# A change to a kernel

A Trainium2 kernel in Tile for eight cores. Each change is traced through the code before it is run; then its result is given, and at the end why.

## The inputs

From the reference program:

~~~python
kernel_name = 'mk_cond_seq_d1_seqx_r4_5a38b0'
_drawn_inputs = setup_float32
def setup_float32(seed: int=0):
    np.random.seed(seed)
    _w = jnp.asarray
    def _rec_inputs():
        import jax
        import jax.numpy as jnp
        _rk = jax.random.key(0)
        x = -0.0003929 + 0.9999 * jax.random.normal(jax.random.fold_in(_rk, 1), (16, 256, 256), jnp.float32)
        _lenS = 256 - jax.random.randint(jax.random.fold_in(_rk, 7), (16,), 0, max(1, 256 // 4) + 1, jnp.int32)
        _lenS2 = 256 - jax.random.randint(jax.random.fold_in(_rk, 8), (16,), 0, max(1, 256 // 4) + 1, jnp.int32)
        cond_256 = -0.0209273 + 1.04763 * jax.random.normal(jax.random.fold_in(_rk, 11), (16, 64), jnp.float32)
        return (x, cond_256)
    x, cond_256 = _rec_inputs()
    def _L0_cond_setup():
        import jax, jax.numpy as jnp
        import numpy as np
        EPS = 1e-06
        def act_quant(x):
            scale = 127.0 / jnp.clip(jnp.max(jnp.abs(x), axis=-1, keepdims=True), 1e-05, None)
            return jnp.clip(jnp.round(x * scale), -128.0, 127.0) / scale
        def weight_quant(w):
            scale = 1.0 / jnp.clip(jnp.mean(jnp.abs(w)), 1e-05, None)
            return jnp.clip(jnp.round(w * scale), -1.0, 1.0) / scale
        key = jax.random.key(0)
        k0, k1, k2, k3, k4 = jax.random.split(key, 5)
        B, S, D, FF, C = (4, 1024, 256, 1024, 64)
        return {'x': jax.random.normal(k0, (B, S, D), jnp.float32), 'cond': jax.random.normal(k1, (B, C), jnp.float32), 'norm_w': jax.random.normal(k2, (D, C), jnp.float32) * 0.02, 'up_w': jax.random.normal(k3, (2 * FF, D), jnp.float32) * 0.02, 'down_w': jax.random.normal(k4, (D, FF), jnp.float32) * 0.02}
    _L0_cond_all = _L0_cond_setup()
    _L0_cond_in = {k: v for k, v in _L0_cond_all.items() if k in ('norm_w', 'up_w', 'down_w')}
    del _L0_cond_all
    return {'x': x, 'cond_256': cond_256, 'L0_cond_norm_w': _L0_cond_in['norm_w'], 'L0_cond_up_w': _L0_cond_in['up_w'], 'L0_cond_down_w': _L0_cond_in['down_w']}
def setup_float32(seed=0):
    import zlib
    import numpy as np
    out = dict(_drawn_inputs(seed))
    spreads = {}
    factors = {'cond_256': 8.0, 'L0_cond_norm_w': 8.0}
    for name, (base, spread) in spreads.items():
        noise = np.random.default_rng([zlib.crc32(name.encode()), seed]).standard_normal(out[name].shape)
        drawn = base * np.exp(spread * noise) if base else spread * noise
        out[name] = jnp.asarray(drawn.astype(out[name].dtype))
    for name, factor in factors.items():
        out[name] = (out[name] * factor).astype(out[name].dtype)
    return out
def setup_inputs():
    return {k: jnp.asarray(v).astype(jnp.bfloat16) for k, v in setup_float32(0).items()}
~~~

## The kernel

This version passes the check below.

~~~python
import contextlib
import concourse.bass as bass
import concourse.tile as tile
from concourse import mybir
from concourse.libnrt import PhysicalAddress, logical_to_physical_core_id
from concourse.masks import make_identity
from concourse.replica_groups import get_dma_mask_from_physical
BF16 = mybir.dt.bfloat16
FP16 = mybir.dt.float16
FP32 = mybir.dt.float32
ACT = mybir.ActivationFunctionType
ALU = mybir.AluOpType
AX = mybir.AxisListType
CORES = 8
NT = 4
OFF = 1536.0
def input_shard_spec():
    eight = ("core_a", "core_b", "hbm")
    return {"x": (eight, None, None), "cond_256": (eight, None)}
def kernel(tc, ins, outs):
    nc = tc.nc
    E = mybir.EngineType
    x, cond = ins["x"], ins["cond_256"]
    norm_w, up_w, down_w = ins["L0_cond_norm_w"], ins["L0_cond_up_w"], ins["L0_cond_down_w"]
    out_v = outs[0][:, :, :].rearrange("(r b) (p k) d -> b k p r d", r=CORES, p=128)
    with (
        tc.sbuf_pool(name="const", bufs=1) as cp,
        tc.sbuf_pool(name="work", bufs=1) as wp,
        tc.psum_pool(name="pt", bufs=2) as pt,
        tc.psum_pool(name="pu", bufs=4) as pu,
        tc.psum_pool(name="py", bufs=2) as py,
        contextlib.ExitStack() as stack,
    ):
        def const(name, shape, dt=FP32):
            return cp.tile([128] + shape, dt, name=name)
        groups = [((1, 4), (4, 8))] * (NT - 1) + [((1, 4), (4, 6), (6, 8))]
        slot = {(j, g): i for i, (j, g) in enumerate((j, g) for j in range(NT) for g in groups[j])}
        recv = {
            (j, (lo, hi)): const(f"recv{j}{lo}", [hi - lo, 256], BF16) for j, (lo, hi) in slot
        }
        shared = {key: r[:] for key, r in recv.items()}
        own = [const(f"own{b}", [2, 256], BF16) for b in range(2)]
        out_sb = [own[j // 2][:, j % 2, :] for j in range(NT)]
        x_sb = const("x_sb", [2, 2, 256], BF16)
        nw_sb = const("nw_sb", [2, 64], BF16)
        cd_sb = const("cd_sb", [2, 64], BF16)
        upT = {f0: const(f"upT{f0}", [2, 512], BF16) for f0 in (0, 4, 8, 12)}
        dnT = const("dnT", [8, 256], BF16)
        zero = const("zero", [512], BF16)
        id_b = const("id_b", [128], BF16)
        ones = const("ones", [128])
        nhalf = const("nhalf", [1])
        noff = const("noff", [1])
        warm = const("warm", [1])
        prod = const("prod", [64])
        sc = {(dt, b): const(f"sc{dt}{b}", [1]) for dt in range(2) for b in range(2)}
        hT = {(dt, b): const(f"hT{dt}{b}", [2, 128], BF16) for dt in range(2) for b in range(2)}
        ssq = [const(f"ssq{j}", [1]) for j in range(NT)]
        junk = const("junk", [256], BF16)
        ms = [const(f"ms{j}", [1]) for j in range(NT)]
        rstd = [const(f"rstd{j}", [2]) for j in range(2)]
        fl2 = [const(f"fl{b}", [2]) for b in range(2)]
        fl = [fl2[j // 2][:, j % 2 : j % 2 + 1] for j in range(NT)]
        cap = [const(f"cap{j}", [1]) for j in range(NT)]
        vs = {(3, 0): const("vs30", [512])}
        asum = const("asum", [1])
        absw = [const(f"absw{h}", [4, 256], BF16) for h in range(2)]
        ones_b = const("ones_b", [1], BF16)
        mean = const("mean", [1])
        wsc = const("wsc", [1])
        ta = [const(f"ta{h}", [4, 256], FP16) for h in range(2)]
        wqT = [const(f"wqT{h}", [4, 256], FP16) for h in range(2)]
        id_h = const("id_h", [128], FP16)
        cut = (2, 3)
        hq = [const(f"hq{j}", [1025 + (j in cut)], BF16) for j in range(NT)]
        sq = [const(f"sq{j}", [1]) for j in range(NT)]
        qo = [const(f"qo{j}", [1024], FP16) for j in range(NT)]
        bm = [const(f"bm{j}", [1]) for j in range(NT)]
        rb = [const(f"rb{j}", [1]) for j in range(NT)]
        u2 = [const(f"u{b}", [2]) for b in range(2)]
        u = [u2[j // 2][:, j % 2 : j % 2 + 1] for j in range(NT)]
        rr = [const(f"rr{j}", [1]) for j in range(2)]
        dx = [const(f"dx{j}", [128], BF16) for j in range(2)]
        inv = [const(f"inv{j}", [1]) for j in range(NT)]
        qT = [[const(f"qT{j}{h}", [4, 128], FP16) for h in range(2)] for j in range(NT)]
        psx, pvg, gg, psy = {}, {}, {}, {}
        def load_up(f0):
            nc.sync.dma_start_transpose(upT[f0][:], up_w[f0 * 128 : f0 * 128 + 512, :])
        def load_dn():
            nc.sync.dma_start_transpose(dnT[:], down_w[:, :])
        def warm_mm(n):
            pw = py.tile([128, 512], FP32, name="pw", tag="y")
            for _ in range(n):
                nc.tensor.matmul(pw[:], zero[:, 0:128], zero[:], start=True, stop=True)
        def square(j):
            nc.scalar.activation(
                junk[:], x_sb[:, j // 2, j % 2, :], ACT.Square, accum_out=ssq[j][:]
            )
        in_t = ((2, 0, "g"), (2, 0, "v"), (0, 1, "v"), (1, 1, "v"))
        def up_half(j, ch, which):
            pool, tag = (pt, "t") if (j, ch, which) in in_t else (pu, "u")
            ps = pool.tile([128, 512], FP32, name="p" + which, tag=tag)
            pvg[j, ch, which] = ps
            f0 = 4 * ch + (8 if which == "g" else 0)
            for dt in range(2):
                nc.tensor.matmul(
                    ps[:], hT[dt, j // 2][:, j % 2, :], upT[f0][:, dt, :],
                    start=dt == 0, stop=dt == 1,
                )
        def up_first(which):
            f0 = 8 if which == "g" else 0
            for i in range(2):
                pool, tag = (pu, "u") if which == "g" else (py, "y")
                ps = pool.tile([128, 256], FP32, name="p" + which, tag=tag)
                pvg[0, i, which, 0] = ps
                for dt in range(2):
                    nc.tensor.matmul(
                        ps[:], hT[dt, 0][:, 0, :], upT[f0][:, dt, i * 256 : i * 256 + 256],
                        start=dt == 0, stop=dt == 1,
                    )
        def gelu_first(i):
            g = wp.tile([128, 256], FP32, name="g", tag=f"g00{i}")
            gg[0, i, 0] = g
            nc.scalar.activation(g[:], pvg[0, i, "g", 0][:], ACT.Gelu, scale=rstd[0][:, 0:1])
        def mult_first(i):
            nc.vector.tensor_tensor(
                hq[0][:, i * 256 : i * 256 + 256], pvg[0, i, "v", 0][:], gg[0, i, 0][:], ALU.mult
            )
        def up_mm(j, ch):
            up_half(j, ch, "g")
            up_half(j, ch, "v")
        def gelu(j, ch):
            g = wp.tile([128, 512], vs[j, ch].dtype if (j, ch) in vs else FP32, name="g", tag=f"g{j}{ch}")
            gg[j, ch] = g
            nc.scalar.activation(g[:], pvg[j, ch, "g"][:], ACT.Gelu, scale=rstd[j // 2][:, j % 2 : j % 2 + 1])
        def mult(j, ch):
            v = vs[j, ch] if (j, ch) in vs else pvg[j, ch, "v"]
            nc.vector.tensor_tensor(
                hq[j][:, ch * 512 : (ch + 1) * 512], v[:], gg[j, ch][:], ALU.mult
            )
        def copy_v(j, ch):
            nc.scalar.activation(vs[j, ch][:], pvg[j, ch, "v"][:], ACT.Copy)
        def mult_p(j, ch):
            nc.gpsimd.tensor_tensor(
                hq[j][:, ch * 512 : (ch + 1) * 512], vs[j, ch][:], gg[j, ch][:], ALU.mult
            )
        def absmax(j, ch, part=0):
            width = 256 if j in cut else 512
            with nc.allow_low_precision(reason="a maximum of bf16 values is a bf16 value"):
                nc.vector.tensor_reduce(
                    bm[j][:] if ch else hq[j][:, 1024 + part : 1025 + part],
                    hq[j][:, 512:] if ch else hq[j][:, part * 256 : part * 256 + width],
                    AX.X, ALU.max, apply_absolute_value=True,
                )
        def s_rcp(j):
            nc.vector.reciprocal(rb[j][:], bm[j][:])
        def s_s(j):
            nc.vector.tensor_scalar(sq[j][:], rb[j][:], 127.0, cap[j][:], ALU.mult, ALU.min)
        def s_inv(j):
            nc.vector.scalar_tensor_tensor(
                inv[j][:], bm[j][:], fl[j][:], u[j][:], ALU.max, ALU.mult
            )
        def quant(j, h, eng):
            cols = slice(h * 512, (h + 1) * 512)
            eng.tensor_scalar(qo[j][:, cols], hq[j][:, cols], sq[j][:], OFF, ALU.mult, ALU.add)
        def trans_q(j, h):
            pool, tag = (pt, "t") if j < 2 else (pu, "u")
            pq = pool.tile([128, 4, 128], FP32, name="pq", tag=tag)
            for k in range(4):
                f = h * 4 + k
                nc.tensor.matmul(
                    pq[:, k, :], qo[j][:, f * 128 : (f + 1) * 128], id_h[:],
                    start=True, stop=True,
                )
            return pq
        def evac_a(j, h, pq, lo=0, hi=4):
            nc.scalar.activation(qT[j][h][:, lo:hi, :], pq[:, lo:hi, :], ACT.Copy, bias=-OFF)
        def evac_v(j, h, pq):
            nc.vector.tensor_scalar_add(qT[j][h][:], pq[:], -OFF)
        started = set()
        def y_mm(j, lhsT, rhs, stop):
            if j not in started:
                psy[j] = py.tile([128, 256], FP32, name="ps_y", tag="y")
            nc.tensor.matmul(psy[j][:], lhsT, rhs, start=j not in started, stop=stop)
            started.add(j)
        def y_half(j, h, stop=False, ks=range(4)):
            for k in ks:
                y_mm(j, qT[j][h][:, k, :], wqT[h][:, k, :], stop and k == 3)
        def fin(j):
            nc.vector.scalar_tensor_tensor(
                out_sb[j][:], psy[j][:], inv[j][:], x_sb[:, j // 2, j % 2, :], ALU.mult, ALU.add
            )
        def mk_u(b):
            if b == 0:
                nc.gpsimd.tensor_scalar(u2[b][:], fl2[b][:], wsc[:], 1e5, ALU.mult, ALU.mult)
            else:
                nc.gpsimd.tensor_scalar(
                    u2[b][:], rstd[b][:], mean[:], 1 / 127.0, ALU.mult, ALU.mult
                )
        def s_r(j):
            nc.vector.tensor_tensor(
                rr[j][:].bitcast(BF16)[:, 1:2], sq[j][:], u[j][:], ALU.mult
            )
        def s_rinv(j):
            nc.vector.reciprocal(inv[j][:], rr[j][:])
        def mk_dx(j):
            nc.gpsimd.tensor_scalar(dx[j][:], id_b[:], rr[j][:], 1.0, ALU.mult, ALU.mult)
        def y_x(j, stop=False):
            y_mm(j, dx[j][:], x_sb[:, j // 2, j % 2, :], stop)
        def fin_a(j):
            nc.scalar.activation(out_sb[j][:], psy[j][:], ACT.Copy, scale=inv[j][:])
        def mk_rstd(j):
            nc.vector.tensor_scalar(ms[j][:], ssq[j][:], 1.0 / 256.0, 1e-6, ALU.mult, ALU.add)
            nc.gpsimd.tensor_tensor(rstd[j // 2][:, j % 2 : j % 2 + 1], ms[j][:], nhalf[:], ALU.pow)
        def mk_floor(j):
            nc.gpsimd.tensor_scalar(
                fl[j][:], ms[j][:], rstd[j // 2][:, j % 2 : j % 2 + 1], 1e-5, ALU.mult, ALU.mult
            )
        def mk_cap(j):
            nc.gpsimd.tensor_scalar(
                cap[j][:], rstd[j // 2][:, j % 2 : j % 2 + 1], 127e5, 1.0, ALU.mult, ALU.mult
            )
        def scale_col(dt, b):
            nc.vector.tensor_tensor_reduce(
                prod[:], nw_sb[:, dt, :], cd_sb[:, b, :], 1.0, 1.0, ALU.mult, ALU.add,
                sc[dt, b][:],
            )
        def scale_x(dt, b):
            nc.vector.tensor_scalar_mul(hT[dt, b][:], psx[b][:, dt], sc[dt, b][:])
        def trans_x(b):
            ps = pt.tile([128, 2, 2, 128], BF16, name="psx", tag="t")
            psx[b] = ps
            for dt in range(2):
                for k in range(2):
                    nc.tensor.transpose(
                        ps[:, dt, k, :], x_sb[:, b, k, dt * 128 : (dt + 1) * 128], id_b[:]
                    )
        def abs_dve(h):
            nc.vector.tensor_scalar(
                absw[h][:].bitcast(mybir.dt.uint32),
                dnT[:, 4 * h : 4 * h + 4, :].bitcast(mybir.dt.uint32),
                0x7FFF7FFF, None, ALU.bitwise_and,
            )
        def abs_pe():
            ps = py.tile([128, 1], FP32, name="ps_a", tag="y")
            for i in range(16):
                c = i % 2 * 128
                nc.tensor.matmul(
                    ps[:], absw[i // 8][:, i // 2 % 4, c : c + 128], ones_b[:],
                    start=i == 0, stop=i == 15,
                )
            return ps
        def mean_abs(ps):
            nc.vector.tensor_copy(out=asum[:], in_=ps[:])
            ps_m = py.tile([128, 1], FP32, name="ps_m", tag="y")
            nc.tensor.matmul(ps_m[:], ones[:], asum[:], start=True, stop=True)
            return ps_m
        def mk_mean(ps_m):
            nc.vector.tensor_scalar(mean[:], ps_m[:], 1.0 / 262144.0, 1e-5, ALU.mult, ALU.max)
        def mk_wsc():
            nc.vector.reciprocal(wsc[:], mean[:])
        def ternary_a(h, eng):
            eng.tensor_scalar(
                ta[h][:], dnT[:, h * 4 : h * 4 + 4, :], wsc[:], OFF, ALU.mult, ALU.add
            )
        def ternary_b(h):
            nc.scalar.activation(wqT[h][:], ta[h][:], ACT.Sign, bias=noff[:])
        def gather(j):
            for arm in tc.SwitchCoreId([E.Pool, E.SP], n=128):
                base = arm.logical - arm.logical % 8
                rank = arm.logical % 8
                phys = [
                    logical_to_physical_core_id(base + r, arm.node_id_4, trn_type="TRN2")
                    for r in range(8)
                ]
                masks = [get_dma_mask_from_physical(p, phys[0]) for p in phys]
                if rank == 0:
                    if j == 0:
                        cc.wait_entry_barrier(synchronizes=list(shared.values()))
                    b, k = j // 2, j % 2
                    if k == 1:
                        nc.gpsimd.dma_start(out=out_v[b, :, :, 0, :].rearrange("k p d -> p k d"), in_=own[b][:])
                    for lo, hi in groups[j]:
                        recvd = recv[j, (lo, hi)]
                        inc = sum(m.bit_count() for m in masks[lo:hi])
                        cc.wait_inc(cc.sems[slot[j, (lo, hi)]], inc, acquire=[shared[j, (lo, hi)]])
                        nc.sync.dma_start(
                            out=out_v[b, k, :, lo:hi, :], in_=recvd[:]
                        )
                else:
                    pa = PhysicalAddress.from_phys(phys[0], node_id=arm.node_id_4)
                    to = next(g for g in groups[j] if g[0] <= rank < g[1])
                    cc.remote_dma(
                        recv[j, to][:, rank - to[0], :], out_sb[j][:],
                        remote_sem=cc.sems[slot[j, to]], pid=pa.pnc, routing_id=pa.rid,
                        dma_engine_mask=masks[rank], local_sem=cc.sems[len(slot)],
                    )
                    if j == NT - 1:
                        cc.wait_inc(
                            cc.sems[len(slot)], NT * masks[rank].bit_count(),
                            acquire_for_writing=[o[:] for o in out_sb], block_collective=True,
                        )
        with tc.manual_schedule(engines={E.PE, E.Activation, E.DVE, E.SP, E.Pool}):
            nc.sync.dma_start(
                out=x_sb[:], in_=x[:, :, :].rearrange("b (p k) d -> p b k d", p=128)
            )
            nc.scalar.dma_start(out=cd_sb[:], in_=cond[:, :].partition_broadcast(128))
            nc.gpsimd.dma_start(out=nw_sb[:], in_=norm_w[:, :].rearrange("(t p) c -> p t c", p=128))
            load_up(8)
            load_up(0)
            load_dn()
            load_up(12)
            load_up(4)
            nc.vector.memzero(zero[:])
            nc.vector.memset(warm[:], 0.0)
            nc.scalar.activation(warm[:], warm[:], ACT.Gelu)
            make_identity(nc, id_b[:])
            nc.vector.memset(nhalf[:], -0.5)
            nc.vector.memset(ones_b[:], 1.0)
            nc.vector.memset(noff[:], -OFF)
            nc.vector.memset(ones[:], 1.0)
            nc.vector.tensor_copy(out=id_h[:], in_=id_b[:])
            for t in rr:
                nc.vector.memset(t[:], 0.0)
            warm_mm(5)
            trans_x(0)
            trans_x(1)
            warm_mm(1)
            square(0)
            scale_col(0, 0)
            mk_rstd(0)
            scale_col(1, 0)
            scale_x(0, 0)
            scale_x(1, 0)
            square(1)
            mk_rstd(1)
            scale_col(0, 1)
            scale_col(1, 1)
            scale_x(0, 1)
            scale_x(1, 1)
            square(2)
            mk_rstd(2)
            square(3)
            mk_rstd(3)
            up_first("g")
            gelu_first(0)
            gelu_first(1)
            up_first("v")
            mult_first(0)
            mult_first(1)
            up_mm(1, 0)
            gelu(1, 0)
            up_mm(2, 0)
            gelu(2, 0)
            absmax(0, 0)
            mult(1, 0)
            up_mm(3, 0)
            gelu(3, 0)
            for j in range(4):
                mk_floor(j)
            for j in range(4):
                mk_cap(j)
            abs_dve(0)
            abs_dve(1)
            mult(2, 0)
            copy_v(3, 0)
            mult_p(3, 0)
            ps_a = abs_pe()
            up_half(0, 1, "g")
            gelu(0, 1)
            ps_m = mean_abs(ps_a)
            absmax(1, 0)
            mk_mean(ps_m)
            up_half(0, 1, "v")
            up_half(1, 1, "g")
            gelu(1, 1)
            up_half(2, 1, "g")
            up_half(1, 1, "v")
            up_half(2, 1, "v")
            absmax(2, 0, 0)
            mk_wsc()
            ternary_a(0, nc.gpsimd)
            mult(0, 1)
            ternary_a(1, nc.gpsimd)
            cc = stack.enter_context(
                tc.collective(
                    replica_groups=[list(range(CORES))],
                    shared_outs=list(shared.values()),
                    sems=len(slot) + 1,
                )
            )
            gelu(2, 1)
            ternary_b(0)
            ternary_b(1)
            absmax(0, 1)
            s_rcp(0)
            absmax(2, 0, 1)
            s_s(0)
            mult(1, 1)
            quant(0, 0, nc.gpsimd)
            mk_u(0)
            quant(0, 1, nc.gpsimd)
            absmax(1, 1)
            absmax(3, 0, 0)
            up_mm(3, 1)
            pq = [trans_q(0, 0), trans_q(0, 1)]
            evac_a(0, 0, pq[0])
            evac_a(0, 1, pq[1])
            y_half(0, 0)
            gelu(3, 1)
            s_rcp(1)
            s_r(0)
            s_s(1)
            s_rinv(0)
            mult(2, 1)
            absmax(3, 0, 1)
            quant(1, 0, nc.gpsimd)
            mk_dx(0)
            quant(1, 1, nc.gpsimd)
            pq10 = trans_q(1, 0)
            absmax(2, 1)
            evac_a(1, 0, pq10)
            y_half(0, 1)
            y_x(0, True)
            pq11 = trans_q(1, 1)
            fin_a(0)
            evac_a(1, 1, pq11)
            y_half(1, 0)
            s_rcp(2)
            s_r(1)
            s_s(2)
            s_rinv(1)
            quant(2, 0, nc.gpsimd)
            mk_dx(1)
            gather(0)
            quant(2, 1, nc.gpsimd)
            mult(3, 1)
            pq20 = trans_q(2, 0)
            y_half(1, 1)
            y_x(1, True)
            pq21 = trans_q(2, 1)
            absmax(3, 1)
            evac_a(2, 0, pq20)
            fin_a(1)
            mk_u(1)
            evac_a(2, 1, pq21)
            gather(1)
            s_rcp(3)
            s_s(3)
            quant(3, 0, nc.vector)
            quant(3, 1, nc.vector)
            s_inv(2)
            s_inv(3)
            y_half(2, 0)
            pq = [trans_q(3, 0), trans_q(3, 1)]
            y_half(2, 1, True)
            evac_a(3, 0, pq[0], 0, 2)
            evac_a(3, 0, pq[0], 2, 4)
            evac_v(3, 1, pq[1])
            fin(2)
            gather(2)
            y_half(3, 0)
            y_half(3, 1, True)
            fin(3)
            gather(3)
~~~

## The check

Each version is built for the chip and then run in the instruction-level simulator with its race detector on. The run must end, and the outputs must be finite and agree with the reference within bounds. A version can fail by a data race, a semaphore race, a deadlock, NaN or inf, wrong values, a read of memory that it has not written, or a refusal by the build. The simulator fills memory that was never written with NaN and refuses most reads of bytes that still belong to an earlier tile. Tile gives a tile its slot at its first write; tiles of one tag take their slots in the order in which the code first writes them, while other ready work may be reordered; a deadlock over slots is found when the kernel is built.

## Change 1, to the kernel above

~~~diff
--- before.py
+++ after.py
@@ -79,8 +79,7 @@
         rb = [const(f"rb{j}", [1]) for j in range(NT)]
         u2 = [const(f"u{b}", [2]) for b in range(2)]
         u = [u2[j // 2][:, j % 2 : j % 2 + 1] for j in range(NT)]
-        rr = [const(f"rr{j}", [1]) for j in range(2)]
-        dx = [const(f"dx{j}", [128], BF16) for j in range(2)]
+        c127 = const("c127", [1])
         inv = [const(f"inv{j}", [1]) for j in range(NT)]
         qT = [[const(f"qT{j}{h}", [4, 128], FP16) for h in range(2)] for j in range(NT)]
         psx, pvg, gg, psy = {}, {}, {}, {}
@@ -156,6 +155,9 @@
             nc.vector.reciprocal(rb[j][:], bm[j][:])
         def s_s(j):
             nc.vector.tensor_scalar(sq[j][:], rb[j][:], 127.0, cap[j][:], ALU.mult, ALU.min)
+        def s_div(j):
+            nc.gpsimd.tensor_tensor(rb[j][:], c127[:], bm[j][:], ALU.divide)
+            nc.gpsimd.tensor_tensor(sq[j][:], rb[j][:], cap[j][:], ALU.min)
         def s_inv(j):
             nc.vector.scalar_tensor_tensor(
                 inv[j][:], bm[j][:], fl[j][:], u[j][:], ALU.max, ALU.mult
@@ -175,8 +177,8 @@
             return pq
         def evac_a(j, h, pq, lo=0, hi=4):
             nc.scalar.activation(qT[j][h][:, lo:hi, :], pq[:, lo:hi, :], ACT.Copy, bias=-OFF)
-        def evac_v(j, h, pq):
-            nc.vector.tensor_scalar_add(qT[j][h][:], pq[:], -OFF)
+        def evac_v(j, h, pq, lo=0, hi=4):
+            nc.vector.tensor_scalar_add(qT[j][h][:, lo:hi, :], pq[:, lo:hi, :], -OFF)
         started = set()
         def y_mm(j, lhsT, rhs, stop):
             if j not in started:
@@ -191,24 +193,7 @@
                 out_sb[j][:], psy[j][:], inv[j][:], x_sb[:, j // 2, j % 2, :], ALU.mult, ALU.add
             )
         def mk_u(b):
-            if b == 0:
-                nc.gpsimd.tensor_scalar(u2[b][:], fl2[b][:], wsc[:], 1e5, ALU.mult, ALU.mult)
-            else:
-                nc.gpsimd.tensor_scalar(
-                    u2[b][:], rstd[b][:], mean[:], 1 / 127.0, ALU.mult, ALU.mult
-                )
-        def s_r(j):
-            nc.vector.tensor_tensor(
-                rr[j][:].bitcast(BF16)[:, 1:2], sq[j][:], u[j][:], ALU.mult
-            )
-        def s_rinv(j):
-            nc.vector.reciprocal(inv[j][:], rr[j][:])
-        def mk_dx(j):
-            nc.gpsimd.tensor_scalar(dx[j][:], id_b[:], rr[j][:], 1.0, ALU.mult, ALU.mult)
-        def y_x(j, stop=False):
-            y_mm(j, dx[j][:], x_sb[:, j // 2, j % 2, :], stop)
-        def fin_a(j):
-            nc.scalar.activation(out_sb[j][:], psy[j][:], ACT.Copy, scale=inv[j][:])
+            nc.vector.tensor_scalar(u2[b][:], rstd[b][:], mean[:], 1 / 127.0, ALU.mult, ALU.mult)
         def mk_rstd(j):
             nc.vector.tensor_scalar(ms[j][:], ssq[j][:], 1.0 / 256.0, 1e-6, ALU.mult, ALU.add)
             nc.gpsimd.tensor_tensor(rstd[j // 2][:, j % 2 : j % 2 + 1], ms[j][:], nhalf[:], ALU.pow)
@@ -320,8 +305,7 @@
             nc.vector.memset(noff[:], -OFF)
             nc.vector.memset(ones[:], 1.0)
             nc.vector.tensor_copy(out=id_h[:], in_=id_b[:])
-            for t in rr:
-                nc.vector.memset(t[:], 0.0)
+            nc.vector.memset(c127[:], 127.0)
             warm_mm(5)
             trans_x(0)
             trans_x(1)
@@ -398,65 +382,58 @@
             s_s(0)
             mult(1, 1)
             quant(0, 0, nc.gpsimd)
-            mk_u(0)
             quant(0, 1, nc.gpsimd)
             absmax(1, 1)
+            mult(2, 1)
+            s_div(1)
             absmax(3, 0, 0)
+            absmax(2, 1)
+            mk_u(0)
+            mk_u(1)
+            absmax(3, 0, 1)
+            s_inv(0)
+            s_inv(1)
             up_mm(3, 1)
             pq = [trans_q(0, 0), trans_q(0, 1)]
             evac_a(0, 0, pq[0])
             evac_a(0, 1, pq[1])
             y_half(0, 0)
             gelu(3, 1)
-            s_rcp(1)
-            s_r(0)
-            s_s(1)
-            s_rinv(0)
-            mult(2, 1)
-            absmax(3, 0, 1)
             quant(1, 0, nc.gpsimd)
-            mk_dx(0)
             quant(1, 1, nc.gpsimd)
+            s_div(2)
+            quant(2, 0, nc.gpsimd)
+            quant(2, 1, nc.gpsimd)
             pq10 = trans_q(1, 0)
-            absmax(2, 1)
             evac_a(1, 0, pq10)
-            y_half(0, 1)
-            y_x(0, True)
+            y_half(0, 1, True)
             pq11 = trans_q(1, 1)
-            fin_a(0)
             evac_a(1, 1, pq11)
+            mult(3, 1)
+            fin(0)
+            gather(0)
+            absmax(3, 1)
             y_half(1, 0)
-            s_rcp(2)
-            s_r(1)
-            s_s(2)
-            s_rinv(1)
-            quant(2, 0, nc.gpsimd)
-            mk_dx(1)
-            gather(0)
-            quant(2, 1, nc.gpsimd)
-            mult(3, 1)
             pq20 = trans_q(2, 0)
-            y_half(1, 1)
-            y_x(1, True)
+            y_half(1, 1, True)
             pq21 = trans_q(2, 1)
-            absmax(3, 1)
             evac_a(2, 0, pq20)
-            fin_a(1)
-            mk_u(1)
             evac_a(2, 1, pq21)
-            gather(1)
+            s_inv(2)
             s_rcp(3)
+            s_inv(3)
             s_s(3)
             quant(3, 0, nc.vector)
             quant(3, 1, nc.vector)
-            s_inv(2)
-            s_inv(3)
+            fin(1)
+            gather(1)
             y_half(2, 0)
             pq = [trans_q(3, 0), trans_q(3, 1)]
             y_half(2, 1, True)
             evac_a(3, 0, pq[0], 0, 2)
             evac_a(3, 0, pq[0], 2, 4)
-            evac_v(3, 1, pq[1])
+            evac_v(3, 1, pq[1], 0, 2)
+            evac_a(3, 1, pq[1], 2, 4)
             fin(2)
             gather(2)
             y_half(3, 0)
~~~

### Trace

1. The diff, hunk by hunk.
 - Hunk 1: `rr` (two [128,1] FP32) and `dx` (two [128,128] BF16) go; `c127` ([128,1] FP32) comes.
 - Hunk 2: new `s_div(j)` on GpSimd writes `rb[j]`, `sq[j]` from `c127`, `bm[j]`, `cap[j]`.
 - Hunk 3: `evac_v` gains `lo`, `hi`.
 - Hunk 4: `mk_u` becomes one Vector form; `s_r`, `s_rinv`, `mk_dx`, `y_x`, `fin_a` go.
 - Hunk 5: the memsets of `rr` become a memset of `c127`.
 - Hunk 6: the tail is reordered. Tiles 0 and 1 end with `s_inv` and `fin`, `gather(0)` and `gather(1)` move, and `evac_v(3, 1)` splits into a Vector half and a Scalar half. Tags touched by the new order: "t", "u", "y".

2. Stale names. `rr`, `dx`, `s_r`, `s_rinv`, `mk_dx`, `y_x` and `fin_a` have no call left in the new tail: `fin_a(0)` became `fin(0)`, `fin_a(1)` became `fin(1)`, and `y_half(0, 1, True)` replaces the `y_x` stop. `fl2` is still written through `fl` and `wsc` is still read by `ternary_a`. No undefined name. SBUF shrinks by about 0.5 KiB per partition.

3. The first read of `c127`. `nc.vector.memset(c127[:], 127.0)` stands in the preamble; `s_div(1)` reads it much later on another engine, and Tile puts in the semaphore. `bm[1]` comes from `absmax(1, 1)`, printed before `s_div(1)`; `bm[2]` from `absmax(2, 1)`, printed before `s_div(2)`; `cap` from `mk_cap` far earlier. All reads have writers.

4. Are the operands of `s_div` legal? All are SBUF FP32 [128,1], and GpSimd is barred from PSUM only. `ALU.divide` and `ALU.min` are new as GpSimd tensor_tensor operations; the kernel already uses `ALU.pow` there through the same call. The Trainium skill does not say which ALU operations GpSimd takes, so this stays a small residual risk. The second operation reads the `rb[j]` that the first wrote, on the same partitions and so on the same Q7 core; Tile supplies any wait.

5. Arithmetic for tiles 0 and 1. `sq = min(127/bm, 127e5*rstd)`. Its inverse is `max(bm, 1e-5/rstd)/127`. `fl = ms*rstd*1e-5`, which is 1e-5/rstd. So `s_inv` gives `max(bm, fl) * rstd*mean/127`, which is rstd*mean/sq. The old route was `rr = sq*ms*rstd*wsc`, then inv = 1/rr = mean*rstd/sq, with x added as x*rr before the scaling. The new `fin` computes psy*inv + x directly. The two agree, and the new one avoids the BF16 rounding of `rr`. A zero `bm` would give inf in either version; the maximum over 1024 drawn values is not zero.

6. `mk_u(0)` and `mk_u(1)` on Vector: is `mean` ready? `mk_mean(ps_m)` is printed before. `rstd[b]` has both columns from `mk_rstd(0..3)`. One pointer scalar and one immediate; legal. `s_inv(0)` and `s_inv(1)` follow `mk_u`; `s_inv(2)` follows `absmax(2, 1)`; `s_inv(3)` follows `absmax(3, 1)`.

7. Do the reordered maxima still include the partial columns? For j = 3, `hq[3]` has 1026 columns; parts 0 and 1 write columns 1024 and 1025, and `absmax(3, 1)` reduces `hq[3][:, 512:]`. The Vector order is `absmax(3, 0, 0)`, `absmax(3, 0, 1)`, `mult(3, 1)`, `fin(0)`, `absmax(3, 1)`. For j = 2 both parts precede `mult(2, 1)` and `absmax(2, 1)`. For j = 1 `absmax(1, 0)` is early. No column is read unwritten.

8. Tag "u", four slots. The late sequence is g(1,1), g(2,1), v(2,1), g(3,1), v(3,1), pq20, pq21, pq30, pq31. pq20 needs g(2,1) released by `gelu(2, 1)`; pq21 needs v(2,1), released by `mult(2, 1)`, now earlier; pq30 needs `gelu(3, 1)`; pq31 needs `mult(3, 1)`. Each reader is printed before the tile it frees. Tag "t", two slots: pq00 and pq01 need `mult(0, 1)` and `mult(1, 1)`; pq10 and pq11 need `evac_a(0, 0)` and `evac_a(0, 1)`. All are earlier in the text.

9. Tag "y", two slots: psy[0], psy[1], psy[2], psy[3]. psy[2] is first written in `y_half(2, 0)` and needs `fin(0)`; psy[3] in `y_half(3, 0)` needs `fin(1)`. Both are printed before. `fin` is now on Vector, so is there a cycle? `fin(0)` sits behind `mult(3, 1)`, which waits for `gelu(3, 1)`, which sits on Scalar behind `evac_a(0, 1)`, which waits for trans_q(0, 1) on PE. It also waits for `y_half(0, 1, True)`, behind trans_q(1, 0), which waits for `quant(1, 0, nc.gpsimd)`, behind `s_div(1)`, which waits for `absmax(1, 1)`, earlier on Vector. No edge goes forward in the text. `fin(1)` sits ahead of `evac_v(3, 1, ...)` and waits for `y_half(1, 1, True)`, behind `trans_q(2, 0)`, which needs `quant(2, 0)`, behind `s_div(2)`, which needs `absmax(2, 1)`; again all earlier.

10. Accumulation flags. For j = 0, `y_half(0, 0)` issues start at k = 0 only; `y_half(0, 1, True)` stops at k = 3. Each psy tile holds its own bank, so another group's start does not clear its bits.

11. The split evacuation. `evac_v(3, 1, pq[1], 0, 2)` on Vector and `evac_a(3, 1, pq[1], 2, 4)` on Scalar read columns 0 to 255 and 256 to 511 of one bank, on the same quadrants. The Trainium skill's PSUM page says that even ScalarE read with VectorE read on one bank × quadrant collides, disjoint columns included. Does anything separate them? Both read the same tile `pq[1]`, and Tile tracks dependencies by bank, serializing any same-bank pair of two engines within a tensor. So the Scalar half waits for the Vector half. Does that wait close a cycle? The Vector half waits for trans_q(3, 1) and earlier Vector work only. It closes. The outputs `qT[3][1][:, 0:2]` and `[:, 2:4]` are disjoint and together cover the four k read by `y_half(3, 1, True)`.

12. Gathers. `gather(0)` now follows all Pool quants, so Pool has no compute left behind its waits; `s_rcp(3)`, `s_s(3)` and `quant(3, ...)` are on Vector. `gather(0)` reads out_sb[0], written by `fin(0)` just above it; `gather(1)` comes after `fin(1)`, and rank 0's DMA of `own[0][:]` reads both halves after both fins. While gather(0)'s remote DMA reads `own[0][:, 0, :]`, `fin(1)` writes `own[0][:, 1, :]`: different bytes. Semaphore slots, `inc` counts and the final `NT * masks[rank].bit_count()` wait are unaltered, and gathers remain in the order 0 to 3 on every core.

13. Weighing. The riskiest new access is the two-engine read of `pq[1]`; it closes on the same-tile bank dependency between `evac_v(3, 1, pq[1], 0, 2)` and `evac_a(3, 1, pq[1], 2, 4)`. A refusal of `ALU.divide` on GpSimd is possible but nothing printed supports it. Slots, order, values and gathers all hold, so the forecast is a pass.

Verdict before the run: it passes the check (chance of passing: 84 in 100).

### Result

The version was refused by the build.

~~~text
AssertionError: tensor_tensor on nc.gpsimd: divide with in0 dt.float32, in1 dt.float32 and out dt.float32 has no Pool-engine datapath: with a floating-point out the Pool engine runs only pow, or add, subtract and mult on floating-point inputs (neuron-cc: NCC_IBIR766 "the Pool engine only supports pow/add/subtract/mult for float TensorTensor", or NCC_IXCG966 / NCC_IXCG083 when in0 is a 32- or 64-bit integer); use nc.vector.tensor_tensor
~~~

## Trying a fix

The message refuses a GpSimd `tensor_tensor` with `divide` and float32 inputs and output; with a floating-point output that engine runs only pow, add, subtract and mult. The line is the first of `s_div`, `nc.gpsimd.tensor_tensor(rb[j][:], c127[:], bm[j][:], ALU.divide)`, first traced by `s_div(1)`. The next line is the same slip: its `ALU.min` is outside that list too and would be refused next. The other floating-point `tensor_tensor` calls on GpSimd use pow or mult. A repair has to supply min(127 / bm, cap) from operations the build takes. Pow could replace the division, but the minimum would still need another form. `s_rcp` and `s_s` compute the same value on Vector and already pass for tiles 0 and 3, so `s_div` calls them; `c127` loses its reader and goes.

~~~diff
--- before.py
+++ after.py
@@ -80,5 +80,4 @@
         u2 = [const(f"u{b}", [2]) for b in range(2)]
         u = [u2[j // 2][:, j % 2 : j % 2 + 1] for j in range(NT)]
-        c127 = const("c127", [1])
         inv = [const(f"inv{j}", [1]) for j in range(NT)]
         qT = [[const(f"qT{j}{h}", [4, 128], FP16) for h in range(2)] for j in range(NT)]
@@ -157,6 +156,6 @@
             nc.vector.tensor_scalar(sq[j][:], rb[j][:], 127.0, cap[j][:], ALU.mult, ALU.min)
         def s_div(j):
-            nc.gpsimd.tensor_tensor(rb[j][:], c127[:], bm[j][:], ALU.divide)
-            nc.gpsimd.tensor_tensor(sq[j][:], rb[j][:], cap[j][:], ALU.min)
+            s_rcp(j)
+            s_s(j)
         def s_inv(j):
             nc.vector.scalar_tensor_tensor(
@@ -306,5 +305,4 @@
             nc.vector.memset(ones[:], 1.0)
             nc.vector.tensor_copy(out=id_h[:], in_=id_b[:])
-            nc.vector.memset(c127[:], 127.0)
             warm_mm(5)
             trans_x(0)
~~~

No GpSimd divide or min is left. On Vector, `s_div(1)` follows `absmax(1, 1)` and `s_div(2)` follows `absmax(2, 1)`; each waits besides only for `cap`, made far earlier, so the Pool quants behind them close no cycle. The reordered tail keeps its slots, and the values are those of the passing route. The remaining risk is a fault that the refusal hid, in the moved gathers or the split evacuation; both appear ordered, so a pass is likely. Chance of passing: 88 in 100.

The patched version passed the check.

The run confirms that the refusal is gone and that the reordered tail passes; the patched version was not run on a chip. The patch cures the fault for the check. It gives up the placement of tiles 1 and 2's scale arithmetic on GpSimd, while a Pool pow could have kept the division there (not run). "the values are those of the passing route" holds for `sq`; `fin` drops the BF16 `rr` for tiles 0 and 1.

## Why change 1 failed

The deciding rule is the build's: for a float output, the Pool engine's `tensor_tensor` takes a short list of ALU operations, and each operation is judged by itself. Before the change these lines were protected by their engine and form: `s_rcp` took a reciprocal and `s_s` ran mult and min as a `tensor_scalar`, both on `nc.vector`.

On a chip. The build refuses this version, so no program exists and nothing reaches a chip.

The trace in hindsight. Step 4 reached the line and cleared it wrongly. It called the operands of `s_div` legal from dtype and memory, then leaned on `ALU.pow` "through the same call" in `mk_rstd`. That use vouches for pow alone. Minimum on Pool was absent altogether from the earlier kernel. Taking the pair operation by operation would have left two with no support. Step 4 did mark a residual risk, but step 13 set it aside because nothing printed supports a refusal, which counts silence as permission.

Step 5's comparison of the two routes stands: `mk_dx` also wrote to a BF16 `dx`, but `rr` already held a BF16 value, so no rounding was left out. Its remark on a zero `bm` is too broad: only `rb` would be infinite, because the minimum with `cap` keeps `sq` finite in both versions. Step 11's dependency between the two halves of `pq[1]` agrees with the patched version, which keeps that split and passes.

To carry over. When a change moves arithmetic to a GpSimd `tensor_tensor` with a float output, check each ALU operation by itself against pow, add, subtract and mult, the last three with float inputs; an accepted pow or mult says nothing about divide or min.
